# A change to a kernel

A Trainium2 kernel in Tile for eight cores. Each change is traced through the code before it is run; then its result is given, and at the end why.

## The inputs

From the reference program:

~~~python
kernel_name = 'mk_xattn_ffn_d1_seqx_r4_d366f7'
~~~

The reference program's inputs, by name, type and shape, before any split over the cores:

~~~text
x: bfloat16 [2, 1024, 256]
ctx_1024: bfloat16 [2, 77, 256]
L0_xattn_ln_m_g: bfloat16 [256]
L0_xattn_ln_m_b: bfloat16 [256]
L0_xattn_ln_l_g: bfloat16 [256]
L0_xattn_ln_l_b: bfloat16 [256]
L0_xattn_Wq: bfloat16 [256, 1024]
L0_xattn_Wkv: bfloat16 [256, 2048]
L0_xattn_Wout: bfloat16 [1024, 256]
L0_ffn_group_centroids: bfloat16 [8, 256]
L0_ffn_expert_centroids: bfloat16 [32, 256]
L0_ffn_bias: bfloat16 [32]
L0_ffn_wg: bfloat16 [32, 256, 512]
L0_ffn_wu: bfloat16 [32, 256, 512]
L0_ffn_wd: bfloat16 [32, 512, 256]
L0_ffn_sg: bfloat16 [256, 512]
L0_ffn_su: bfloat16 [256, 512]
L0_ffn_sd: bfloat16 [512, 256]
~~~

## The kernel

This version passes the check below. Lines that stand in the diff are not repeated here, as marked.

~~~python
from concourse import mybir
import concourse.bass as bass
from concourse.kernels.custom_comms.mesh import tile_mesh_allgather_device, tile_mesh_alltoall_device
BF = mybir.dt.bfloat16
F16 = mybir.dt.float16
F32 = mybir.dt.float32
I32 = mybir.dt.int32
U32 = mybir.dt.uint32
ALU = mybir.AluOpType
ACT = mybir.ActivationFunctionType
AX = mybir.AxisListType
RG = [list(range(8))]
EPS = 1e-5
ALL = ("core_a", "core_b", "hbm")
NK = 1101
# ... lines 16 to 21 stand in the diff
        "L0_ffn_wd": (ALL, None, None),
    }
def kernel(tc, ins, outs):
    nc = tc.nc
    out = outs[0]
    x = ins["x"]
    ctx = ins["ctx_1024"]
    PSUM = bass.MemoryType.PSUM
    with (
        tc.sbuf_pool(name="cst", bufs=1) as cst,
        tc.sbuf_pool(name="big", bufs=1) as big,
        tc.sbuf_pool(name="wk", bufs=3) as wk,
        tc.sbuf_pool(name="sm", bufs=4) as sm,
        tc.tile_pool(name="dr", bufs=1, space=bass.MemoryType.DRAM) as dr,
        tc.tile_pool(name="psS", bufs=2, space=PSUM) as psS,
# ... lines 37 to 48 stand in the diff
        wkv = ins["L0_xattn_Wkv"]
        gbb = cst.tile([128, 4, 2], BF, name="gbb")
# ... lines 51 to 69 stand in the diff
        biasb = cst.tile([128, 32], BF, name="biasb")
        nc.sync.dma_start(out=biasb[:], in_=ins["L0_ffn_bias"][:].unsqueeze(0).to_broadcast([128, 32]))
        wo = big.tile([128, 8, 256], BF, name="wo")
        nc.sync.dma_start(out=wo[:], in_=ins["L0_xattn_Wout"].rearrange("(c p) f -> p c f", p=128))
        sg = big.tile([128, 2, 512], BF, name="sg")
        su = big.tile([128, 2, 512], BF, name="su")
        sd = big.tile([128, 4, 256], BF, name="sd")
        nc.sync.dma_start(out=sg[:], in_=ins["L0_ffn_sg"].rearrange("(c p) f -> p c f", p=128))
        nc.sync.dma_start(out=su[:], in_=ins["L0_ffn_su"].rearrange("(c p) f -> p c f", p=128))
        nc.sync.dma_start(out=sd[:], in_=ins["L0_ffn_sd"].rearrange("(c p) f -> p c f", p=128))
        wg = big.tile([128, 4, 2, 512], BF, name="wg")
        wu = big.tile([128, 4, 2, 512], BF, name="wu")
        wd = big.tile([128, 4, 4, 256], BF, name="wd")
        for e in range(4):
            nc.sync.dma_start(out=wg[:, e], in_=ins["L0_ffn_wg"][e].rearrange("(c p) f -> p c f", p=128))
            nc.sync.dma_start(out=wu[:, e], in_=ins["L0_ffn_wu"][e].rearrange("(c p) f -> p c f", p=128))
            nc.sync.dma_start(out=wd[:, e], in_=ins["L0_ffn_wd"][e].rearrange("(c p) f -> p c f", p=128))
        warm = cst.tile([128, 512], BF, name="warm")
        nc.vector.memset(warm[:], 1.0)
        ones_b = warm[:, 0:128]
        onesf = cst.tile([128, 128], F32, name="onesf")
        nc.gpsimd.memset(onesf[:], 1.0)
        nhalf = cst.tile([128, 16], F32, name="nhalf")
        nc.vector.memset(nhalf[:], -0.5)
        idb = cst.tile([128, 128], BF, name="idb")
        nc.gpsimd.affine_select(out=idb[:], in_=ones_b, compare_op=ALU.is_equal, fill=0.0, base=0, pattern=[[-1, 128]], channel_multiplier=1)
        idf = cst.tile([128, 128], F32, name="idf")
        nc.gpsimd.affine_select(out=idf[:], in_=onesf[:], compare_op=ALU.is_equal, fill=0.0, base=0, pattern=[[-1, 128]], channel_multiplier=1)
        ut = cst.tile([128, 128], BF, name="ut")
# ... lines 99 to 109 stand in the diff
        msk = cst.tile([128, 4, 16], F32, name="msk")
        val = cst.tile([128, 4, 16, 3], F32, name="val")
        part = dr.tile([2048 + 384, 256], BF, name="part")
        zt = big.tile([128, 2048], BF, name="zt")
        def moe_consts():
            nc.gpsimd.iota(tokf[:], [[128, 16]], base=0, channel_multiplier=1, allow_small_or_imprecise_dtypes=True)
            nc.gpsimd.iota(iop[:], [[1, 128], [0, 16]], base=0, channel_multiplier=0, allow_small_or_imprecise_dtypes=True)
            nc.gpsimd.iota(trash[:], [[128, 3]], base=2048, channel_multiplier=1, allow_small_or_imprecise_dtypes=True)
            nc.gpsimd.memset(msk[:], 1.0)
            nc.gpsimd.memset(msk[:, :, 0:1], 0.0)
            nc.gpsimd.memset(val[:], 1.0)
            for e in range(4):
                nc.gpsimd.tensor_copy(val[:, e, :, 0], tokf[:])
            nc.gpsimd.memset(zt[:], 0.0)
# ... lines 124 to 212 stand in the diff
            nk = 128 if c < 8 else 77
            ps = psS.tile([128, 2, 512], F32, name="ps")
            for h in range(2):
                nc.tensor.matmul(ps[:nk, h, :], lhsT=kT[b][64 * h:64 * h + 64, c * 128:c * 128 + nk], rhs=qT[b][64 * h:64 * h + 64, qb * 512:(qb + 1) * 512], start=True, stop=True)
            pe = wk.tile([128, 2, 512], BF, name="pe", bufs=4)
            nc.scalar.activation(out=pe[:nk], in_=ps[:nk], func=ACT.Exp, scale=0.125)
            pes[i] = pe
        def mix(i):
            blk, c = divmod(i, 9)
            b, qb = divmod(blk, 2)
            nk = 128 if c < 8 else 77
            if c == 0:
                pos[blk] = [psO.tile([128, 4, 65], F32, name=f"po{h}") for h in range(2)]
            po = pos[blk]
            pe = pes.pop(i)
            for h in range(2):
                for q in range(4):
                    nc.tensor.matmul(po[h][:, q, :], lhsT=pe[:nk, h, q * 128:(q + 1) * 128], rhs=vs[b][:nk, c, h, :], start=(c == 0 and q == 0), stop=(c == 8), skip_group_check=True)
            if c < 8:
# ... lines 232 to 240 stand in the diff
            nc.vector.tensor_copy(oT[b][:, qb * 512:(qb + 1) * 512], pt[:])
        oA = [big.tile([128, 8, 128], BF, name=f"oA{b}") for b in range(2)]
        x1 = [big.tile([128, 256], F32, name=f"x1{b}") for b in range(2)]
        xfT = big.tile([128, 2, 256], BF, name="xfT")
        cT = cst.tile([128, 2, 40], F32, name="cT")
        xall = dr.tile([2048, 256], BF, name="xall")
        gl = [big.tile([128, 8, 4], F32, name=f"gl{b}") for b in range(2)]
        def centroids():
            cf = sm.tile([40, 256], F32, name="cf")
            cs = sm.tile([40, 1], F32, name="cs")
            cm = sm.tile([40, 1], F32, name="cm")
            cq = sm.tile([40, 256], F32, name="cq")
            nc.vector.tensor_copy(cf[:], cen[:])
            nc.vector.scalar_tensor_tensor(out=cq[:], in0=cf[:], scalar=1.0, in1=cf[:], op0=ALU.mult, op1=ALU.mult, accum_out=cs[:])
            nc.vector.tensor_reduce(out=cm[:], in_=cf[:], axis=AX.X, op=ALU.add)
            nc.vector.tensor_scalar(out=cs[:], in0=cs[:], scalar1=1e-24, scalar2=None, op0=ALU.max)
            nc.vector.tensor_scalar(out=cm[:], in0=cm[:], scalar1=1.0 / 256, scalar2=None, op0=ALU.mult)
            rc = sm.tile([40, 1], F32, name="crc")
            nc.gpsimd.tensor_tensor(out=rc[:], in0=cs[:], in1=nhalf[:40, 0:1], op=ALU.pow)
            nc.vector.tensor_scalar(out=cf[:], in0=cf[:], scalar1=cm[:], scalar2=rc[:], op0=ALU.subtract, op1=ALU.mult)
            pc = psM.tile([128, 2, 40], F32, name="pm", tag="pm")
# ... lines 262 to 275 stand in the diff
            nc.vector.bn_stats(out=st[:], in_=x1[b][:])
            pt = psM.tile([128, 2, 128], F32, name="pm", tag="pm")
            for h in range(2):
# ... lines 279 to 355 stand in the diff
        gaf = val[:, :, :, 1]
        selb = big.tile([128, 4, 16], BF, name="selb")
        nc.vector.tensor_scalar(out=selb[:], in0=gaf, scalar1=0.0, scalar2=None, op0=ALU.is_gt)
        sb2 = selb[:].rearrange("p e c -> p (e c)")
        inc = big.tile([128, 64], F32, name="inc")
        nc.vector.tensor_tensor_scan(out=inc[:], data0=msk[:].rearrange("p e c -> p (e c)"), data1=sb2, initial=0.0, op0=ALU.mult, op1=ALU.add)
        exc = big.tile([128, 64], BF, name="exc")
        nc.vector.tensor_tensor(out=exc[:], in0=inc[:], in1=sb2, op=ALU.subtract)
        pp = psM.tile([128, 64], F32, name="pm", tag="pm")
        nc.tensor.matmul(pp[:], lhsT=ut[:], rhs=sb2, start=True, stop=False)
        nc.tensor.matmul(pp[:], lhsT=ones_b, rhs=exc[:], start=False, stop=True)
        pen = big.tile([128, 64], F32, name="pen")
        nc.vector.tensor_scalar(out=pen[:], in0=sb2, scalar1=-4096.0, scalar2=4096.0, op0=ALU.mult, op1=ALU.add)
        posi = big.tile([128, 64], I32, name="posi")
        nc.vector.tensor_tensor(out=posi[:], in0=pp[:], in1=pen[:], op=ALU.add)
        loi = big.tile([128, 64], I32, name="loi")
        nc.vector.tensor_scalar(out=loi[:], in0=posi[:], scalar1=127, scalar2=None, op0=ALU.bitwise_and)
        lof = big.tile([128, 4, 16], F16, name="lof")
        nc.vector.tensor_copy(lof[:].rearrange("p e c -> p (e c)"), loi[:])
        hii = big.tile([128, 64], I32, name="hii")
        nc.vector.tensor_scalar(out=hii[:], in0=posi[:], scalar1=7, scalar2=None, op0=ALU.logical_shift_right)
        hif = big.tile([128, 64, 1], F32, name="hif")
        nc.vector.tensor_copy(hif[:, :, 0], hii[:])
        ob = big.tile([128, 64, 3, 3], F16, name="ob")
        vf = val[:].rearrange("p e c f -> p (e c) f")
        gidx = big.tile([128, 4, 3], I32, name="gidx")
        tr = big.tile([128, 4, 3], F32, name="tr")
        sidx = big.tile([128, 4, 3], I32, name="sidx")
        inf = big.tile([128, 4, 3, 3], F32, name="inf")
        xg = [big.tile([128, 3, 256], BF, name=f"xg{e}") for e in range(4)]
        NS = (128, 128, 64)
        def index(e):
            oa = wk.tile([128, 128, 16], F16, name="oa", bufs=2)
            nc.vector.tensor_tensor(out=oa[:], in0=iop[:], in1=lof[:, e, :].unsqueeze(1).to_broadcast([128, 128, 16]), op=ALU.is_equal)
            if e == 0:
                for j in range(3):
                    nc.vector.scalar_tensor_tensor(out=ob[:, :, j, :], in0=hif[:].to_broadcast([128, 64, 3]), scalar=float(j), in1=vf, op0=ALU.is_equal, op1=ALU.mult)
            pi = psM.tile([128, 3, 3], F32, name="pm", tag="pm")
            for c in range(16):
                nc.tensor.matmul(pi[:], lhsT=oa[:, :, c], rhs=ob[:, e * 16 + c], start=(c == 0), stop=(c == 15))
            nc.vector.tensor_copy(gidx[:, e], pi[:, :, 0])
            for j in range(3):
                n = NS[j]
                nc.gpsimd.indirect_dma_start(out=xg[e][:n, j, :], out_offset=None, in_=xall[:], in_offset=bass.IndirectOffsetOnAxis(ap=gidx[:n, e, j:j + 1].bitcast(U32), axis=0))
# ... lines 400 to 469 stand in the diff
~~~

## The check

Each version is built for the chip and then run in the instruction-level simulator with its race detector on. The run must end, and the outputs must be finite and agree with the reference within bounds. A version can fail by a data race, a semaphore race, a deadlock, NaN or inf, wrong values, a read of memory that it has not written, or a refusal by the build. The simulator fills memory that was never written with NaN and refuses most reads of bytes that still belong to an earlier tile. Tile gives a tile its slot at its first write; tiles of one tag take their slots in the order in which the code first writes them, while other ready work may be reordered; a deadlock over slots is found when the kernel is built.

## Change 1, to the kernel above

~~~diff
--- before.py
+++ after.py
@@ -16,6 +16,7 @@
 CAP = 320
 def input_shard_spec():
     return {
+        "x": (None, ALL, None),
         "L0_xattn_Wq": (None, ALL),
         "L0_ffn_wg": (ALL, None, None),
         "L0_ffn_wu": (ALL, None, None),
@@ -37,12 +38,11 @@
         tc.tile_pool(name="psO", bufs=1, space=PSUM) as psO,
         tc.tile_pool(name="psM", bufs=2, space=PSUM) as psM,
     ):
-        xs = [[big.tile([128, 4, 256], BF, name=f"xs{b}{g}") for g in range(2)] for b in range(2)]
+        xs = big.tile([128, 2, 256], BF, name="xs")
+        for b in range(2):
+            (nc.sync, nc.scalar)[b].dma_start(out=xs[:, b, :], in_=x[b])
+        pid = nc.sync.partition_id()
         xc = [big.tile([77, 256], BF, name=f"xc{b}") for b in range(2)]
-        def load_x(eng, b, g):
-            eng.dma_start(out=xs[b][g][:], in_=x[b, 512 * g:512 * g + 512, :].rearrange("(t p) f -> p t f", p=128))
-        load_x(nc.sync, 0, 0)
-        pid = nc.sync.partition_id()
         wq = big.tile([128, 2, 128], BF, name="wq")
         wk_ = big.tile([128, 2, 128], BF, name="wk_")
         wv = big.tile([128, 2, 128], BF, name="wv")
@@ -51,19 +51,13 @@
         GB = ["ln_l_g", "ln_l_b", "ln_m_g", "ln_m_b"]
         for i in range(2):
             nc.scalar.dma_start(out=gbb[:, i, :], in_=ins["L0_xattn_" + GB[i]].rearrange("(c p) -> p c", p=128))
+        nc.sync.dma_start(out=wk_[:], in_=wkv[:, bass.ds(pid * 128, 128)].rearrange("(c p) f -> p c f", p=128))
         nc.scalar.dma_start(out=wq[:], in_=ins["L0_xattn_Wq"].rearrange("(c p) f -> p c f", p=128))
-        nc.sync.dma_start(out=wk_[:], in_=wkv[:, bass.ds(pid * 128, 128)].rearrange("(c p) f -> p c f", p=128))
-        load_x(nc.scalar, 0, 1)
         nc.sync.dma_start(out=wv[:], in_=wkv[:, bass.ds(pid * 128 + 1024, 128)].rearrange("(c p) f -> p c f", p=128))
-        nc.scalar.dma_start(out=xc[0][:], in_=ctx[0])
+        for b in range(2):
+            nc.sync.dma_start(out=xc[b][:], in_=ctx[b])
         for i in range(2, 4):
-            nc.scalar.dma_start(out=gbb[:, i, :], in_=ins["L0_xattn_" + GB[i]].rearrange("(c p) -> p c", p=128))
-        load_x(nc.sync, 1, 0)
-        load_x(nc.sync, 1, 1)
-        nc.sync.dma_start(out=xc[1][:], in_=ctx[1])
-        xr = [big.tile([128, 256], BF, name=f"xr{b}") for b in range(2)]
-        for b in range(2):
-            nc.sync.dma_start(out=xr[b][:], in_=x[b, bass.ds(pid * 128, 128), :])
+            nc.sync.dma_start(out=gbb[:, i, :], in_=ins["L0_xattn_" + GB[i]].rearrange("(c p) -> p c", p=128))
         cen = cst.tile([40, 256], BF, name="cen")
         nc.sync.dma_start(out=cen[0:8, :], in_=ins["L0_ffn_group_centroids"][:, :])
         nc.sync.dma_start(out=cen[8:40, :], in_=ins["L0_ffn_expert_centroids"][:, :])
@@ -99,11 +93,6 @@
         nc.gpsimd.affine_select(out=ut[:], in_=ones_b, compare_op=ALU.is_gt, fill=0.0, base=0, pattern=[[1, 128]], channel_multiplier=-1)
         actw = cst.tile([128, 1], F32, name="actw")
         nc.scalar.activation(out=actw[:], in_=nhalf[:, 0:1], func=ACT.Exp)
-        def warm_pe(n):
-            pw = psS.tile([128, 2, 512], F32, name="ps")
-            for i in range(n):
-                nc.tensor.matmul(pw[:, 0, :], lhsT=warm[:, 0:128], rhs=warm[:], start=True, stop=True)
-        warm_pe(12)
         tokf = cst.tile([128, 16], F32, name="tokf")
         iop = cst.tile([128, 128, 16], F16, name="iop")
         trash = cst.tile([128, 3], F32, name="trash")
@@ -124,89 +113,146 @@
             for i in range(2):
                 nc.sync.dma_start(out=part[i * 1024:(i + 1) * 1024, :].rearrange("(p a) f -> p (a f)", p=128), in_=zt[:])
             nc.sync.dma_start(out=part[2048:2432, :].rearrange("(p a) f -> p (a f)", p=128), in_=zt[:, 0:768])
-        latT = [big.tile([128, 2, NK], BF, name=f"latT{b}") for b in range(2)]
+        lt = [big.tile([128, 2, 128], BF, name=f"lt{b}") for b in range(2)]
+        latT = [big.tile([128, 8, 2, 128], BF, name=f"latT{b}") for b in range(2)]
+        latC = [big.tile([128, 2, 77], BF, name=f"latC{b}") for b in range(2)]
         qT = [big.tile([128, 1024], BF, name=f"qT{b}") for b in range(2)]
         kT = [big.tile([128, NK], BF, name=f"kT{b}") for b in range(2)]
         vs = [big.tile([128, 9, 2, 65], BF, name=f"vs{b}") for b in range(2)]
         for b in range(2):
             nc.gpsimd.memset(vs[b][:, :, :, 64:65], 1.0)
         gb = cst.tile([128, 4, 2], F32, name="gb")
-        nc.gpsimd.tensor_copy(gb[:, 0:2], gbb[:, 0:2])
-        def stats(xsrc, nt, np_, c1, c0, tag):
-            st = sm.tile([128, 2, 6], F32, name="st" + tag)
-            mv = sm.tile([128, 2, 2], F32, name="mv" + tag)
-            for t in range(nt):
-                nc.vector.bn_stats(out=st[:np_, t], in_=xsrc(t))
-            for t in range(nt):
-                nc.vector.bn_aggr(out=mv[:np_, t], in_=st[:np_, t])
-            vv = sm.tile([128, 2], F32, name="vv" + tag)
-            nc.vector.tensor_scalar(out=vv[:np_, :nt], in0=mv[:np_, :nt, 1], scalar1=c1, scalar2=c0, op0=ALU.mult, op1=ALU.add)
-            rs = sm.tile([128, 2], F32, name="rs" + tag)
-            nc.gpsimd.tensor_tensor(out=rs[:np_, :nt], in0=vv[:np_, :nt], in1=nhalf[:np_, :nt], op=ALU.pow)
-            return mv, rs
-        def prep(b):
-            fast = b == 0
+        nc.vector.tensor_copy(gb[:, 0:2], gbb[:, 0:2])
+        class Norm:
+            def __init__(self, xsrc, nt, np_, c1, c0, tag):
+                self.a = (xsrc, np_, c1, c0)
+                self.st = sm.tile([128, 4, 6], F32, name="st" + tag)
+                self.mv = sm.tile([128, 4, 2], F32, name="mv" + tag)
+                self.vv = sm.tile([128, 4], F32, name="vv" + tag)
+                self.rs = sm.tile([128, 4], F32, name="rs" + tag)
+            def stat(self, *ts):
+                xsrc, n, c1, c0 = self.a
+                for t in ts:
+                    nc.vector.bn_stats(out=self.st[:n, t], in_=xsrc(t))
+            def rstd(self, t0, t1):
+                xsrc, n, c1, c0 = self.a
+                for t in range(t0, t1):
+                    nc.vector.bn_aggr(out=self.mv[:n, t], in_=self.st[:n, t])
+                nc.vector.tensor_scalar(out=self.vv[:n, t0:t1], in0=self.mv[:n, t0:t1, 1], scalar1=c1, scalar2=c0, op0=ALU.mult, op1=ALU.add)
+                nc.gpsimd.tensor_tensor(out=self.rs[:n, t0:t1], in0=self.vv[:n, t0:t1], in1=nhalf[:n, t0:t1], op=ALU.pow)
+            def zed(self, t):
+                xsrc, n, c1, c0 = self.a
+                z = wk.tile([128, 256], BF, name="z", bufs=6)
+                nc.vector.tensor_scalar(out=z[:n], in0=xsrc(t), scalar1=self.mv[:n, t, 0:1], scalar2=self.rs[:n, t:t + 1], op0=ALU.subtract, op1=ALU.mult)
+                return z
+        def flip(pt, z, np_=128):
+            for h in range(2):
+                nc.tensor.transpose(pt[:, h, 0:np_], z[:np_, h * 128:(h + 1) * 128], idb[:np_, :np_])
+        def aff(eng, dst, src, i0, h):
+            if eng is nc.scalar:
+                nc.scalar.activation(out=dst, in_=src, func=ACT.Identity, scale=gb[:, i0, h:h + 1], bias=gb[:, i0 + 1, h:h + 1])
+            else:
+                nc.vector.tensor_scalar(out=dst, in0=src, scalar1=gb[:, i0, h:h + 1], scalar2=gb[:, i0 + 1, h:h + 1], op0=ALU.mult, op1=ALU.add)
+        def bank(tag):
+            if tag == "pm":
+                return psM.tile([128, 512], F32, name="pm", tag="pm")
+            return psO.tile([128, 512], F32, name="pj", tag=tag)
+        def qk_mm(b, w, g, tag="pm"):
+            pp = bank(tag)
+            for h in range(2):
+                nc.tensor.matmul(pp[:], lhsT=w[:, h, :], rhs=latT[b][:, 4 * g:4 * g + 4, h, :], start=(h == 0), stop=(h == 1))
+            return pp
+        def q_cp(eng, b, g, pp):
+            (nc.scalar.copy if eng is nc.scalar else nc.vector.tensor_copy)(out=qT[b][:, 512 * g:512 * g + 512], in_=pp[:])
+        def k_cp(b, g, pp):
+            nc.vector.tensor_copy(kT[b][:, 512 * g:512 * g + 512], pp[:])
+        def v_mm(b, g, tag="pm"):
+            pv = bank(tag)
+            for t in range(4):
+                for h in range(2):
+                    nc.tensor.matmul(pv[:, t * 128:(t + 1) * 128], lhsT=latT[b][:, g * 4 + t, h, :], rhs=wv[:, h, :], start=(h == 0), stop=(h == 1))
+            return pv
+        def v_cp(b, g, pv):
+            nc.vector.tensor_copy(vs[b][:, g * 4:g * 4 + 4, :, 0:64], pv[:].rearrange("p (t h d) -> p t h d", t=4, h=2))
+        def c_lat(b, z):
+            pt = psM.tile([128, 2, 512], BF, name="pm", tag="pm")
+            flip(pt, z, 77)
+            for h in range(2):
+                aff(nc.vector, latC[b][:, h, :], pt[:, h, 0:77], 2, h)
+        def c_kv(b):
+            pp = psM.tile([128, 512], F32, name="pm", tag="pm")
+            for h in range(2):
+                nc.tensor.matmul(pp[:, 0:77], lhsT=wk_[:, h, :], rhs=latC[b][:, h, :], start=(h == 0), stop=(h == 1))
+            pv = psM.tile([128, 512], F32, name="pm", tag="pm")
+            for h in range(2):
+                nc.tensor.matmul(pv[:77, 0:128], lhsT=latC[b][:, h, :], rhs=wv[:, h, :], start=(h == 0), stop=(h == 1))
+            nc.vector.tensor_copy(kT[b][:, 1024:NK], pp[:, 0:77])
+            nc.vector.tensor_copy(vs[b][:77, 8, :, 0:64], pv[:77, 0:128].rearrange("p (h d) -> p h d", h=2))
+        def warm_pe(n, pool=None):
+            if pool is psS:
+                fill = psS.tile([128, 2, 512], F32, name="ps")[:, 0, :]
+            else:
+                fill = psO.tile([128, 512], F32, name="fill", tag="po1")[:]
+            for i in range(n):
+                nc.tensor.matmul(fill, lhsT=warm[:, 0:128], rhs=warm[:], start=True, stop=True)
+        nrm = [Norm(lambda t, b=b: xs[:, b, :], 1, 128, 1.0 + EPS, EPS * EPS, f"x{b}") for b in range(2)]
+        nrc = [Norm(lambda t, b=b: xc[b][:], 1, 77, 1.0, EPS, f"c{b}") for b in range(2)]
+        def lead():
+            for b in range(2):
+                nrm[b].stat(0)
+                nrm[b].rstd(0, 1)
+            for b in range(2):
+                pt = psM.tile([128, 2, 512], BF, name="pm", tag="pm")
+                flip(pt, nrm[b].zed(0))
+                if b == 0:
+                    warm_pe(9)
+                for h in range(2):
+                    aff((nc.vector, nc.scalar)[h], lt[b][:, h, :], pt[:, h, 0:128], 0, h)
+                tile_mesh_allgather_device(tc, latT[b][:], lt[b][:], "R p h f -> S p R h f", replica_groups=RG)
+            nrc[0].stat(0)
+            nrc[0].rstd(0, 1)
+            nrc[1].stat(0)
+            nrc[1].rstd(0, 1)
+            nc.vector.tensor_copy(gb[:, 2:4], gbb[:, 2:4])
+            zc = nrc[0].zed(0)
+            pk = qk_mm(0, wk_, 0)
+            pq = qk_mm(0, wq, 0)
+            pk1 = qk_mm(0, wk_, 1, "po0")
+            k_cp(0, 0, pk)
+            q_cp(nc.scalar, 0, 0, pq)
+            k_cp(0, 1, pk1)
+            return zc
+        def rest0(zc):
+            v_cp(0, 0, v_mm(0, 0, "po1"))
+            yield
+            v_cp(0, 1, v_mm(0, 1))
+            yield
+            c_lat(0, zc)
+            yield
+            c_kv(0)
+            yield
+            q_cp(nc.vector, 0, 1, qk_mm(0, wq, 1))
+            yield
+        def prep1():
+            zc = nrc[1].zed(0)
             for g in range(2):
-                sr = []
-                for t2 in range(2):
-                    sr.append(stats(lambda t: xs[b][g][:, 2 * t2 + t, :], 2, 128, 1.0 + EPS, EPS * EPS, f"x{b}{g}"))
+                k_cp(1, g, qk_mm(1, wk_, g))
+                yield
+                if g == 0:
+                    q_cp(nc.vector, 1, g, qk_mm(1, wq, g))
                     yield
-                pt = psM.tile([128, 2, 512], BF, name="pm", tag="pm")
-                for t in range(4):
-                    mv, rs = sr[t // 2]
-                    z = wk.tile([128, 256], BF, name="z", bufs=4)
-                    nc.vector.tensor_scalar(out=z[:], in0=xs[b][g][:, t, :], scalar1=mv[:, t % 2, 0:1], scalar2=rs[:, t % 2:t % 2 + 1], op0=ALU.subtract, op1=ALU.mult)
-                    for h in range(2):
-                        nc.tensor.transpose(pt[:, h, t * 128:(t + 1) * 128], z[:, h * 128:(h + 1) * 128], idb[:])
-                    if t == 1:
-                        yield
+                v_cp(1, g, v_mm(1, g))
                 yield
-                for h in range(2):
-                    dst = latT[b][:, h, g * 512:(g + 1) * 512]
-                    if fast and g == 0 and h == 1:
-                        nc.scalar.activation(out=dst, in_=pt[:, h, :], func=ACT.Identity, scale=gb[:, 0, h:h + 1], bias=gb[:, 1, h:h + 1])
-                    else:
-                        nc.vector.tensor_scalar(out=dst, in0=pt[:, h, :], scalar1=gb[:, 0, h:h + 1], scalar2=gb[:, 1, h:h + 1], op0=ALU.mult, op1=ALU.add)
-                yield
-                for (w, dst) in ((wk_, kT[b]), (wq, qT[b])):
-                    pp = psM.tile([128, 512], F32, name="pm", tag="pm")
-                    for h in range(2):
-                        nc.tensor.matmul(pp[:], lhsT=w[:, h, :], rhs=latT[b][:, h, g * 512:(g + 1) * 512], start=(h == 0), stop=(h == 1))
-                    if fast and g == 0 and w is wq:
-                        nc.scalar.copy(out=dst[:, g * 512:(g + 1) * 512], in_=pp[:])
-                    else:
-                        nc.vector.tensor_copy(dst[:, g * 512:(g + 1) * 512], pp[:])
-                    yield
-                pv = psM.tile([128, 4, 128], F32, name="pm", tag="pm")
-                for t in range(4):
-                    for h in range(2):
-                        nc.tensor.matmul(pv[:, t, :], lhsT=latT[b][:, h, g * 512 + t * 128:g * 512 + (t + 1) * 128], rhs=wv[:, h, :], start=(h == 0), stop=(h == 1))
-                nc.vector.tensor_copy(vs[b][:, g * 4:g * 4 + 4, :, 0:64], pv[:].rearrange("p t (h d) -> p t h d", h=2))
-                yield
-            if fast:
-                nc.gpsimd.tensor_copy(gb[:, 2:4], gbb[:, 2:4])
-            mv, rs = stats(lambda t: xc[b][:], 1, 77, 1.0, EPS, f"c{b}")
-            z = wk.tile([128, 256], BF, name="z", bufs=4)
-            nc.vector.tensor_scalar(out=z[:77], in0=xc[b][:], scalar1=mv[:77, 0, 0:1], scalar2=rs[:77, 0:1], op0=ALU.subtract, op1=ALU.mult)
-            yield
-            pt = psM.tile([128, 2, 512], BF, name="pm", tag="pm")
-            for h in range(2):
-                nc.tensor.transpose(pt[:, h, 0:77], z[:77, h * 128:(h + 1) * 128], idb[:77, :77])
-            for h in range(2):
-                nc.vector.tensor_scalar(out=latT[b][:, h, 1024:NK], in0=pt[:, h, 0:77], scalar1=gb[:, 2, h:h + 1], scalar2=gb[:, 3, h:h + 1], op0=ALU.mult, op1=ALU.add)
-            yield
-            pp = psM.tile([128, 512], F32, name="pm", tag="pm")
-            for h in range(2):
-                nc.tensor.matmul(pp[:, 0:77], lhsT=wk_[:, h, :], rhs=latT[b][:, h, 1024:NK], start=(h == 0), stop=(h == 1))
-            nc.vector.tensor_copy(kT[b][:, 1024:NK], pp[:, 0:77])
-            pv = psM.tile([128, 4, 128], F32, name="pm", tag="pm")
-            for h in range(2):
-                nc.tensor.matmul(pv[:77, 0, :], lhsT=latT[b][:, h, 1024:NK], rhs=wv[:, h, :], start=(h == 0), stop=(h == 1))
-            nc.vector.tensor_copy(vs[b][:77, 8, :, 0:64], pv[:77, 0, :].rearrange("p (h d) -> p h d", h=2))
+            c_lat(1, zc)
+            yield
+            c_kv(1)
+            yield
+            q_cp(nc.vector, 1, 1, qk_mm(1, wq, 1))
             yield
         oT = [big.tile([128, 1024], BF, name=f"oT{b}") for b in range(2)]
         pes = {}
         pos = {}
+        ons = {}
         def score(i):
             blk, c = divmod(i, 9)
             b, qb = divmod(blk, 2)
@@ -232,9 +278,11 @@
                 return
             on = wk.tile([128, 4, 2, 64], BF, name="on")
             for h in range(2):
-                rc = sm.tile([128, 4, 1], F32, name="rc")
-                nc.vector.reciprocal(out=rc[:], in_=po[h][:, :, 64:65])
-                nc.vector.tensor_tensor(out=on[:, :, h, :], in0=po[h][:, :, 0:64], in1=rc[:].to_broadcast([128, 4, 64]), op=ALU.mult)
+                nc.vector.tensor_tensor(out=on[:, :, h, :], in0=po[h][:, :, 0:64], in1=po[h][:, :, 64:65].to_broadcast([128, 4, 64]), op=ALU.divide)
+            ons[blk] = on
+        def close(blk):
+            b, qb = divmod(blk, 2)
+            on = ons[blk]
             pt = psM.tile([128, 512], BF, name="pm", tag="pm")
             for q in range(4):
                 nc.tensor.transpose(pt[:, q * 128:(q + 1) * 128], on[:, q].rearrange("p h d -> p (h d)"), idb[:])
@@ -262,14 +310,20 @@
             for h in range(2):
                 nc.tensor.transpose(pc[:, h, :], cf[:, h * 128:(h + 1) * 128], idf[:40, :40])
             nc.vector.tensor_copy(cT[:], pc[:])
-        rexp = []
         def post(b):
+            late = b == 1
             tile_mesh_alltoall_device(tc, oA[b][:], oT[b][:], "R p (S f) -> S p R f", replica_groups=RG)
+            if late:
+                warm_pe(9)
             yield
             px = psM.tile([128, 256], F32, name="pm", tag="pm")
             for r in range(8):
                 nc.tensor.matmul(px[:], lhsT=oA[b][:, r, :], rhs=wo[:, r, :], start=(r == 0), stop=(r == 7))
-            nc.vector.tensor_tensor(out=x1[b][:], in0=px[:], in1=xr[b][:], op=ALU.add)
+                if r == 3:
+                    yield
+            nc.vector.tensor_tensor(out=x1[b][:], in0=px[:], in1=xs[:, b, :], op=ALU.add)
+            if late:
+                warm_pe(3)
             yield
             st = sm.tile([128, 6], F32, name="st1")
             mv = sm.tile([128, 2], F32, name="mv1")
@@ -279,77 +333,83 @@
                 nc.tensor.transpose(pt[:, h, :], x1[b][:, h * 128:(h + 1) * 128], idf[:])
             nc.vector.bn_aggr(out=mv[:], in_=st[:])
             av = sm.tile([128, 3], F32, name="av")
-            ra = sm.tile([128, 1], F32, name="ra")
             nc.vector.tensor_scalar(out=av[:, 0:1], in0=mv[:, 1:2], scalar1=EPS, scalar2=None, op0=ALU.add)
-            nc.vector.reciprocal(out=ra[:], in_=av[:, 0:1])
-            nc.vector.scalar_tensor_tensor(out=av[:, 1:2], in0=mv[:, 1:2], scalar=256.0, in1=ra[:], op0=ALU.mult, op1=ALU.mult)
-            nc.vector.tensor_scalar(out=av[:, 1:2], in0=av[:, 1:2], scalar1=1e-24, scalar2=None, op0=ALU.max)
-            rn = sm.tile([128, 3], F32, name="rn")
+            nc.vector.tensor_scalar(out=av[:, 2:3], in0=mv[:, 1:2], scalar1=1e-24, scalar2=1e-24 * EPS, op0=ALU.mult, op1=ALU.add)
+            nc.vector.scalar_tensor_tensor(out=av[:, 1:2], in0=mv[:, 1:2], scalar=256.0, in1=av[:, 2:3], op0=ALU.mult, op1=ALU.max)
+            rn = sm.tile([128, 2], F32, name="rn")
             nc.gpsimd.tensor_tensor(out=rn[:, 0:2], in0=av[:, 0:2], in1=nhalf[:, 0:2], op=ALU.pow)
             xT32 = sm.tile([128, 2, 128], F32, name="xT32")
             nc.vector.tensor_copy(xT32[:], pt[:])
+            if late:
+                warm_pe(3)
             yield
             psc = psM.tile([128, 40], F32, name="pm", tag="pm")
             for h in range(2):
                 nc.tensor.matmul(psc[:], lhsT=xT32[:, h, :], rhs=cT[:, h, :], start=(h == 0), stop=(h == 1))
-            xb = sm.tile([128, 256], BF, name="xb")
-            nc.vector.tensor_scalar(out=xb[:], in0=x1[b][:], scalar1=mv[:, 0:1], scalar2=rn[:, 0:1], op0=ALU.subtract, op1=ALU.mult)
-            nc.vector.tensor_tensor(out=rn[:, 2:3], in0=rn[:, 0:1], in1=rn[:, 1:2], op=ALU.mult)
-            tile_mesh_allgather_device(tc, xall[b * 1024:(b + 1) * 1024, :], xb[:], "R p f -> S (R p) f", replica_groups=RG)
-            yield
-            es = sm.tile([128, 8, 4], F32, name="es")
-            ef = es[:].rearrange("p g e -> p (g e)")
-            nc.vector.scalar_tensor_tensor(out=ef, in0=psc[:, 8:40], scalar=rn[:, 2:3], in1=biasb[:], op0=ALU.mult, op1=ALU.add)
+            if late:
+                warm_pe(2)
             g8 = sm.tile([128, 8], F32, name="g8")
             nc.vector.max(out=g8[:], in_=psc[:, 0:8])
             pn = sm.tile([128, 8, 1], F32, name="pn")
             nc.vector.tensor_scalar(out=pn[:, :, 0], in0=psc[:, 0:8], scalar1=g8[:, 3:4], scalar2=-1e9, op0=ALU.is_lt, op1=ALU.mult)
+            xb = sm.tile([128, 256], BF, name="xb")
+            nc.vector.tensor_scalar(out=xb[:], in0=x1[b][:], scalar1=mv[:, 0:1], scalar2=rn[:, 0:1], op0=ALU.subtract, op1=ALU.mult)
+            tile_mesh_allgather_device(tc, xall[b * 1024:(b + 1) * 1024, :], xb[:], "R p f -> S (R p) f", replica_groups=RG)
+            yield
+            es = sm.tile([128, 8, 4], F32, name="es")
+            ef = es[:].rearrange("p g e -> p (g e)")
+            nc.vector.scalar_tensor_tensor(out=ef, in0=psc[:, 8:40], scalar=rn[:, 1:2], in1=biasb[:], op0=ALU.mult, op1=ALU.add)
             nc.vector.tensor_tensor(out=es[:], in0=es[:], in1=pn[:].to_broadcast([128, 8, 4]), op=ALU.add)
-            yield
             m8 = sm.tile([128, 8], F32, name="m8")
             nc.vector.max(out=m8[:], in_=ef)
             dd = sm.tile([128, 32], F32, name="dd")
             nc.vector.tensor_scalar(out=dd[:], in0=ef, scalar1=m8[:, 0:1], scalar2=-69.0, op0=ALU.subtract, op1=ALU.max)
+            yield
+            ptb = psM.tile([128, 2, 128], BF, name="pm", tag="pm")
+            for h in range(2):
+                nc.tensor.transpose(ptb[:, h, :], xb[:, h * 128:(h + 1) * 128], idb[:])
+            nc.vector.tensor_copy(xfT[:, :, b * 128:(b + 1) * 128], ptb[:])
+            yield
             ee = sm.tile([128, 32], F32, name="ee")
-            rexp.append(nc.scalar.activation(out=ee[:], in_=dd[:], func=ACT.Exp))
+            nc.scalar.activation(out=ee[:], in_=dd[:], func=ACT.Exp)
             ssum = sm.tile([128, 1], F32, name="ssum")
             gu = sm.tile([128, 32], F32, name="gu")
             nc.vector.scalar_tensor_tensor(out=gu[:], in0=ef, scalar=m8[:, 3:4], in1=ee[:], op0=ALU.is_ge, op1=ALU.mult, accum_out=ssum[:])
             gt = sm.tile([128, 32], F32, name="gt")
-            nc.vector.reciprocal(out=ssum[:], in_=ssum[:])
-            nc.vector.tensor_scalar(out=gt[:], in0=gu[:], scalar1=ssum[:], scalar2=None, op0=ALU.mult)
+            nc.vector.tensor_scalar(out=gt[:], in0=gu[:], scalar1=ssum[:], scalar2=None, op0=ALU.divide)
             tile_mesh_alltoall_device(tc, gl[b][:], gt[:], "R p (S f) -> S p R f", replica_groups=RG)
             yield
-            ptb = psM.tile([128, 2, 128], BF, name="pm", tag="pm")
-            for h in range(2):
-                nc.tensor.transpose(ptb[:, h, :], xb[:, h * 128:(h + 1) * 128], idb[:])
-            nc.vector.tensor_copy(xfT[:, :, b * 128:(b + 1) * 128], ptb[:])
-            yield
         LAG = 2
-        p0 = prep(0)
-        p1 = prep(1)
+        p1 = prep1()
         q0 = post(0)
         q1 = post(1)
         def step(gen, n=1):
             for _ in range(n):
                 next(gen, None)
-        step(p0, 8)
+        ET = mybir.EngineType
+        order = tc.manual_schedule(engines={ET.PE, ET.Activation, ET.DVE, ET.Pool})
+        order.__enter__()
+        warm_pe(7)
+        r0 = rest0(lead())
         for i in range(36 + LAG):
             if i < 36:
                 score(i)
-            if i < 4:
-                step(p0, 3)
-                if i == 3:
-                    step(p0, 20)
-                    centroids()
-                    moe_consts()
-            elif i < 18:
-                step(p1, 2)
             if i >= LAG:
                 mix(i - LAG)
-            if i >= 18 + LAG:
+            if i >= 1:
+                step(r0)
+            if i >= 6 and i % 2 == 0:
+                step(p1)
+            if i == 7:
+                moe_consts()
+            if i == 15:
+                centroids()
+            if i >= 1 + LAG and (i - 1 - LAG) % 9 == 8:
+                close((i - 1 - LAG) // 9)
+            if i == 18 + LAG or i >= 24:
                 step(q0)
         step(q0, 20)
+        close(3)
         step(q1, 20)
         for b in range(2):
             nc.vector.tensor_copy(val[:, :, b * 8:b * 8 + 8, 1], gl[b][:].rearrange("p r e -> p e r"))
@@ -400,70 +460,75 @@
             nc.vector.tensor_copy(inf[:, e], pi[:])
             nc.vector.scalar_tensor_tensor(out=tr[:, e], in0=inf[:, e, :, 2], scalar=0.0, in1=trash[:], op0=ALU.is_equal, op1=ALU.mult)
             nc.vector.tensor_tensor(out=sidx[:, e], in0=tr[:, e], in1=inf[:, e, :, 0], op=ALU.add)
-        def shared():
-            py = psO.tile([128, 2, 256], F32, name="py", tag="po0")
-            shT = big.tile([128, 4, 256], BF, name="shT")
-            for hc in range(4):
-                pg = psS.tile([128, 2, 512], F32, name="ps")
-                for i, w in enumerate((sg, su)):
-                    for h in range(2):
-                        nc.tensor.matmul(pg[:, i, 0:256], lhsT=w[:, h, hc * 128:(hc + 1) * 128], rhs=xfT[:, h, :], start=(h == 0), stop=(h == 1))
-                sl = wk.tile([128, 256], BF, name="sl")
-                si = nc.scalar.activation(out=sl[:], in_=pg[:, 0, 0:256], func=ACT.Silu)
-                tc.add_manual_dep(si.ins, rexp[1].ins.name, mybir.DependencyInfo(mybir.DependencyClass.NoSync, mybir.DependencyReason.DATA), reason="one table load")
-                nc.vector.tensor_tensor(out=shT[:, hc, :], in0=sl[:], in1=pg[:, 1, 0:256], op=ALU.mult)
-            for b in range(2):
-                for hc in range(4):
-                    nc.tensor.matmul(py[:, b, :], lhsT=shT[:, hc, b * 128:(b + 1) * 128], rhs=sd[:, hc, :], start=(b == 0 and hc == 0), stop=(b == 1 and hc == 3), skip_group_check=True)
-            for b in range(2):
-                nc.vector.tensor_tensor(out=x1[b][:], in0=py[:, b, :], in1=x1[b][:], op=ALU.add)
-        def expert(e):
-            xgT = wk.tile([128, 2, 320], BF, name="xgT", bufs=2)
+        xgT = {}
+        hT = {}
+        def up(w0, w1, rhs, n, out, hc):
+            pg = psS.tile([128, 2, 512], F32, name="ps")
+            for i, w in enumerate((w0, w1)):
+                for h in range(2):
+                    nc.tensor.matmul(pg[:, i, 0:n], lhsT=w[:, h, hc * 128:(hc + 1) * 128], rhs=rhs[:, h, :], start=(h == 0), stop=(h == 1))
+            sl = wk.tile([128, 320], BF, name="sl")
+            nc.scalar.activation(out=sl[:, 0:n], in_=pg[:, 0, 0:n], func=ACT.Silu)
+            nc.vector.tensor_tensor(out=out[:, hc, :], in0=sl[:, 0:n], in1=pg[:, 1, 0:n], op=ALU.mult)
+        def turn(e):
+            xgT[e] = wk.tile([128, 2, 320], BF, name="xgT", bufs=2)
             ptx = psM.tile([128, 2, 320], BF, name="pm", tag="pm")
             for j in range(3):
                 n = NS[j]
                 for h in range(2):
                     nc.tensor.transpose(ptx[:, h, j * 128:j * 128 + n], xg[e][:n, j, h * 128:(h + 1) * 128], idb[:n, :n])
-            nc.vector.tensor_copy(xgT[:], ptx[:])
-            hT = wk.tile([128, 4, 320], BF, name="hT", bufs=2)
-            for hc in range(4):
-                pg = psS.tile([128, 2, 512], F32, name="ps")
-                for i, w in enumerate((wg, wu)):
-                    for h in range(2):
-                        nc.tensor.matmul(pg[:, i, 0:320], lhsT=w[:, e, h, hc * 128:(hc + 1) * 128], rhs=xgT[:, h, :], start=(h == 0), stop=(h == 1))
-                sl = wk.tile([128, 320], BF, name="sle")
-                nc.scalar.activation(out=sl[:], in_=pg[:, 0, 0:320], func=ACT.Silu)
-                nc.vector.tensor_tensor(out=hT[:, hc, :], in0=sl[:], in1=pg[:, 1, 0:320], op=ALU.mult)
+            nc.vector.tensor_copy(xgT[e][:], ptx[:])
+            hT[e] = wk.tile([128, 4, 320], BF, name="hT", bufs=2)
+        def upe(e, hc):
+            up(wg[:, e], wu[:, e], xgT[e], 320, hT[e], hc)
+        def down(e):
             prev = []
             for j in range(3):
                 n = NS[j]
                 pyy = psO.tile([128, 256], F32, name="pyy", tag=f"po{j % 2}")
                 for hc in range(4):
-                    nc.tensor.matmul(pyy[:n], lhsT=hT[:, hc, j * 128:j * 128 + n], rhs=wd[:, e, hc, :], start=(hc == 0), stop=(hc == 3))
+                    nc.tensor.matmul(pyy[:n], lhsT=hT[e][:, hc, j * 128:j * 128 + n], rhs=wd[:, e, hc, :], start=(hc == 0), stop=(hc == 3))
                 yb = wk.tile([128, 256], BF, name="yb", bufs=6)
                 nc.scalar.activation(out=yb[:n], in_=pyy[:n], func=ACT.Copy, scale=inf[:n, e, j, 1:2])
                 d = nc.gpsimd.indirect_dma_start(out=part[:], out_offset=bass.IndirectOffsetOnAxis(ap=sidx[:n, e, j:j + 1].bitcast(U32), axis=0), in_=yb[:n], in_offset=None, compute_op=ALU.add)
                 for p in prev:
                     tc.declare_no_dep(d.ins, p.ins, reason="rows of one expert are distinct")
                 prev.append(d)
+        shT = big.tile([128, 4, 256], BF, name="shT")
         index(0)
+        for hc in range(4):
+            up(sg, su, xfT, 256, shT, hc)
         index(1)
-        shared()
+        py = psO.tile([128, 2, 256], F32, name="py", tag="po0")
+        for b in range(2):
+            for hc in range(4):
+                nc.tensor.matmul(py[:, b, :], lhsT=shT[:, hc, b * 128:(b + 1) * 128], rhs=sd[:, hc, :], start=(b == 0 and hc == 0), stop=(b == 1 and hc == 3), skip_group_check=True)
+        for b in range(2):
+            nc.vector.tensor_tensor(out=x1[b][:], in0=py[:, b, :], in1=x1[b][:], op=ALU.add)
         index(2)
-        expert(0)
+        turn(0)
+        upe(0, 0)
         index(3)
-        expert(1)
-        expert(2)
-        expert(3)
-        ev = big.tile([128, 8, 2, 256], BF, name="ev")
-        tile_mesh_alltoall_device(tc, ev[:], part[0:2048, :], "R (b S p) f -> S p R b f", sizes=dict(b=2, p=128), replica_groups=RG)
-        py = psO.tile([128, 2, 256], F32, name="py", tag="po0")
-        for r in range(8):
-            nc.tensor.matmul(py[:], lhsT=idb[:], rhs=ev[:, r], start=(r == 0), stop=(r == 7))
-        fin = big.tile([128, 2, 256], BF, name="fin")
-        for b in range(2):
-            nc.vector.tensor_tensor(out=fin[:, b, :], in0=py[:, b, :], in1=x1[b][:], op=ALU.add)
-        fa = big.tile([128, 8, 2, 256], BF, name="fa")
-        tile_mesh_allgather_device(tc, fa[:], fin[:], "R p b f -> S p R b f", replica_groups=RG)
-        for b in range(2):
-            nc.sync.dma_start(out=out[b].rearrange("(r p) f -> p r f", p=128), in_=fa[:, :, b])
+        for hc in range(1, 4):
+            upe(0, hc)
+        for e in range(1, 4):
+            turn(e)
+            upe(e, 0)
+            down(e - 1)
+            for hc in range(1, 4):
+                upe(e, hc)
+        down(3)
+        ev = [big.tile([128, 8, 256], BF, name=f"ev{b}") for b in range(2)]
+        fa = [big.tile([128, 8, 256], BF, name=f"fa{b}") for b in range(2)]
+        for b in range(2):
+            tile_mesh_alltoall_device(tc, ev[b][:], part[b * 1024:(b + 1) * 1024, :], "R (S p) f -> S p R f", sizes=dict(p=128), replica_groups=RG)
+        warm_pe(12, psS)
+        for b in range(2):
+            py = psO.tile([128, 256], F32, name="py", tag=f"po{b}")
+            for r in range(8):
+                nc.tensor.matmul(py[:], lhsT=idb[:], rhs=ev[b][:, r], start=(r == 0), stop=(r == 7))
+            fin = wk.tile([128, 256], BF, name="fin")
+            nc.vector.tensor_tensor(out=fin[:], in0=py[:], in1=x1[b][:], op=ALU.add)
+            tile_mesh_allgather_device(tc, fa[b][:], fin[:], "R p f -> S p R f", replica_groups=RG)
+            nc.sync.dma_start(out=out[b].rearrange("(r p) f -> p r f", p=128), in_=fa[b][:])
+        order.__exit__(None, None, None)
~~~

### Trace

1. Hunks in order.
 - Shard spec: `"x": (None, ALL, None)`, so x is [2,128,256] per core.
 - Loads: one `xs` [128,2,256]; `xr` is gone; `wk_`, `xc` and `gbb` loads are reordered.
 - The early `warm_pe` on `ps` is removed.
 - Prep: `Norm`, `flip`, `aff`, `bank`, `lt`, `latT` [128,8,2,128], `latC`, `lead`, `rest0`, `prep1`; tags pm, po0, po1.
 - `mix`: reciprocal plus multiply becomes one divide; `close` is split off.
 - `post`: new yields, fills on po1, changed `av`/`rn`, gate divide.
 - Driver: `tc.manual_schedule` over PE, Activation, DVE and Pool; new step times.
 - Tail: `up`, `turn`, `upe`, `down`; `ev` and `fa` split per b.

2. Input slice. `xs[:, b, :]` takes `x[b]`, [128,256] on both sides. Core r holds rows 128r to 128r+127 of each batch. The gather pattern `"R p h f -> S p R h f"` places rank R at `latT[:, R]`, so columns 512g to 512g+511 of `qT` come from `4 * g:4 * g + 4`. The residual `in1=xs[:, b, :]` has the rows that `xr` had. Order and shape agree.

3. PSUM space. psS holds 2 x 4 KiB = 4 banks, psO po0 and po1 hold 2, psM holds 2, for 8 in all. Every new tile of tags pm, po0 and po1 is at most 2048 bytes per partition: [128,512] F32 is 2048 and [128,2,512] BF is 2048. Nothing grows.

4. Could slots lock under fixed engine order? In `lead`, the two `pt` tiles are read by `aff` before `pk` and `pq` take pm; `pk1` takes po0. At i=1 `v_mm(0, 0, "po1")` follows fills that only PE touches. At i=2 `mix(0)` takes po0 and po1, whose last readers `k_cp(0, 1, pk1)` and `v_cp` come earlier in code. `pe` has 4 slots and at most 3 live (i, i-1, i-2). `z` has 6 slots for 4 tiles. No wait there points forward.

5. Are keys and values written in time? `score(0)` needs `kT[0]` and `qT[0]` columns from `lead`; `score(4)` reads columns 512 on, from `k_cp(0, 1, pk1)`. `rest0` runs v(0,0) at i=1, v(0,1) at 2, c_lat at 3, c_kv at 4 and q(0,1) at 5. `mix(0)` is at i=2, `mix(4)` at 6, `score(8)` at 8, `score(9)` at 9. Batch 1: i=6 k0, 8 q0, 10 v0, 12 k1, 14 v1, 16 c_lat, 18 c_kv, 20 q1. `score(18)`, `score(26)` and `score(27)` come after their writers. Each read has an earlier writer.

6. `close`: the condition gives blocks 0, 1, 2 at i=11, 20, 29, each one trip after the matching `mix` of chunk 8 (i=10, 19, 28). Block 3 is closed after the loop, before `step(q1, 20)`. At i=20 `close(1)` precedes `step(q0)`, so `oT[0]` is complete when the alltoall reads it.

7. `post(0)` steps fall at i=20, 24, 25, 26, 27, 28, 29, 30. `px` stays open across i=24 to 25 with the `yield` at r==3; no pm tile is taken between, since the last `prep1` work is at i=20. `psc` lives from i=27 to 28; `close(2)` takes pm at 29. `centroids()` at 15 precedes `psc`. Pm is not exhausted.

8. Routing arithmetic. Old product: (var+eps)^-1/2 times (256 var/(var+eps))^-1/2, which is (256 var)^-1/2. New `av[:, 1:2]` is max(256 var, 1e-24(var+eps)), raised to -1/2. These are equal, floor included. `scalar=rn[:, 1:2]` uses the new column. The gate divide has its pointer scalar `ssum` in SBUF.

9. The divide in `mix`. Old: `reciprocal(out=rc[:], in_=po[h][:, :, 64:65])`, then a multiply with `in1=rc[:].to_broadcast(...)`, `rc` in SBUF. New: `in0=po[h][:, :, 0:64], in1=po[h][:, :, 64:65].to_broadcast([128, 4, 64]), op=ALU.divide`. `pos[blk]` comes from `psO`, declared `space=PSUM`. Is `in1` a pointer scalar? It is the second tensor operand of `tensor_tensor`, with 4 distinct values per partition broadcast over 64, so it is a tensor input. Both tensor inputs therefore lie in PSUM. The Trainium skill's page on PSUM allows a VectorE instruction at most one tensor input there; with two, the second reads as zeros and the chip reports nothing. Pointer scalars are exempt, which does not cover this operand.

10. Consequence. It is met at `mix(8)`, i=10, h=0, and repeated for all 4 blocks and both heads. Taken literally on the chip, 0:64 would be divided by zero and `on` would hold inf or NaN. A build that enforces the operand rule stops before that. The skill does not say whether the build tests the rule, nor whether the simulator reproduces the zeros. A lenient path would give the right quotient.

11. Other two-input VectorE work: `up` reads `sl` (SBUF) and `pg` (PSUM); the `x1` adds read one PSUM input; `es` reads `psc` with `biasb`. No second case there.

12. Tail. `hT` has 2 slots: `upe(2, 0)` writes `hT[2]` after `down(0)`, the last reader of `hT[0]`, ran in the e=1 trip. `xgT[2]` follows `upe(0, 3)`. The shared `py` on po0 is read into `x1` before `down(0)` takes po0. `ev[b]` reads `part[b * 1024:(b + 1) * 1024]`, and S p matches row 128S+p. Shapes agree with `out[b]`.

13. Dropping `rexp` removes only an ordering hint for the table load; code order now puts the last Exp before the first Silu. The collectives' bodies and `manual_schedule` are not printed.

14. Weighing. Slots, order and arithmetic hold. The one fault found is the doubled PSUM input of the divide, present on every schedule. It is an illegal operand pair, so refusal at the build is the likeliest first failure, with inf or NaN next if it reaches execution. A pass remains possible if neither the build nor the simulator applies the rule.

Verdict before the run: the build refuses it (chance of passing: 42 in 100).

### Result

The version was refused by the build.

~~~text
AssertionError: tensor_tensor: in0 and in1 cannot both be in PSUM; an instruction reads at most one non-scalar input from PSUM (copy one to SBUF first)
~~~

## Trying a fix

Step 9 found it: in the message, `in0` is `po[h][:, :, 0:64]` and `in1` is the broadcast `po[h][:, :, 64:65]`, both `psO` tiles. The former `reciprocal` into `rc` and multiply bring the denominator to SBUF first. No other printed instruction pairs two PSUM tensors.

~~~diff
--- before.py
+++ after.py
@@ -279,5 +279,7 @@
             on = wk.tile([128, 4, 2, 64], BF, name="on")
             for h in range(2):
-                nc.vector.tensor_tensor(out=on[:, :, h, :], in0=po[h][:, :, 0:64], in1=po[h][:, :, 64:65].to_broadcast([128, 4, 64]), op=ALU.divide)
+                rc = sm.tile([128, 4, 1], F32, name="rc")
+                nc.vector.reciprocal(out=rc[:], in_=po[h][:, :, 64:65])
+                nc.vector.tensor_tensor(out=on[:, :, h, :], in0=po[h][:, :, 0:64], in1=rc[:].to_broadcast([128, 4, 64]), op=ALU.mult)
             ons[blk] = on
         def close(blk):
~~~

Each instruction now has one PSUM tensor input, in a form that the passing version used. `rc` costs 32 bytes per partition in each of four slots and is consumed at once, so it cannot lock a slot. The refusal may have hidden a later fault: the fixed engine order around the collectives, whose bodies are not printed, the gate divide or the split tail exchange. Slots and shapes otherwise hold, so a pass is likelier than not. Chance of passing: 77 in 100.

The patched version stopped with an error in the simulator.

~~~text
concourse.bass_interp.WorkerFailure: Worker process crashed during simulation: 1 (exit code 1), 2 (exit code 1), 3 (exit code 1), 4 (exit code 1), 5 (exit code 1), 6 (exit code 1), 7 (exit code 1), 8 (exit code 1)
Worker 1 raised NotImplementedError: DVE TensorScalarPtr wait:S[DVE_88]>=79 out=[dt.float32@gt_921_set:[[32, 128], [1, 32]]] in=[dt.float32@gu_919_set:[[32, 128], [1, 32]], dt.float32@ssum_918_set:[[1, 128], [1, 1]]] op0=AluOpType.divide reverse0=False op1=AluOpType.bypass reverse1=False apply_transpose=False is_tensor_scalar_addr=False is_scalar_tensor_tensor=False is_tensor_tensor_scan=False negate_second_output=False  update:S[DVE_88]++1 layer=timed_kernel: divide has no VectorE implementation on trn2 (neuron-cc rejects it); use GpSimd
(The other workers' errors are in this exception's `raised`, and on stderr.)
~~~

### A second try, on top of the first

The first try's cause was right and its fault is gone, but another one that it hid now shows: the build completes and the simulator stops. The message names a VectorE `divide` with `out` `gt_921`, inputs `gu_919` and `ssum_918`, all float32. That is the change's `nc.vector.tensor_scalar(out=gt[:], in0=gu[:], scalar1=ssum[:], scalar2=None, op0=ALU.divide)` in `post`. The message says that `divide` has no VectorE implementation on trn2 and points to GpSimd. The operands are all in SBUF, so only the operation is wrong. A repair has to scale `gu` by one over `ssum`. The former `reciprocal` and multiply do that on VectorE and leave the Pool queue, which the new fixed order also governs, as it was. The divide in `mix`, the same slip, went with the first patch, and no other `ALU.divide` is printed.

~~~diff
--- before.py
+++ after.py
@@ -379,5 +379,6 @@
             nc.vector.scalar_tensor_tensor(out=gu[:], in0=ef, scalar=m8[:, 3:4], in1=ee[:], op0=ALU.is_ge, op1=ALU.mult, accum_out=ssum[:])
             gt = sm.tile([128, 32], F32, name="gt")
-            nc.vector.tensor_scalar(out=gt[:], in0=gu[:], scalar1=ssum[:], scalar2=None, op0=ALU.divide)
+            nc.vector.reciprocal(out=ssum[:], in_=ssum[:])
+            nc.vector.tensor_scalar(out=gt[:], in0=gu[:], scalar1=ssum[:], scalar2=None, op0=ALU.mult)
             tile_mesh_alltoall_device(tc, gl[b][:], gt[:], "R p (S f) -> S p R f", replica_groups=RG)
             yield
~~~

The two lines are those of the passing version and take no new tile. `ssum` is at least 1, since the largest score contributes exp(0), so its reciprocal is finite. The build has passed, which rules out a slot deadlock found there. What remains includes whatever follows the first gate computation in the simulator: the second batch, the reordered experts and the tail exchange split by batch, with a race or a wrong value as the risk. No such fault is seen. Chance of passing: 85 in 100.

The patched version passed the check.

The run confirms that the two patches together pass the check; the patched version was not run on a chip. They cure both faults for the check. The first patch alone cleared the refusal and left the gate divide; the second was never run without the first. Given up are both merged divides, of attention and of gates. The rest of the change stays, with its fixed order and the separate `close`, and no further `ALU.divide` is printed.

## Why change 1 failed

The rule, stated by the build and also by the Trainium skill's page on PSUM, is that one VectorE instruction takes at most one tensor input from PSUM; pointer scalars are exempt, broadcast slices are not. Before the change `rc`, an `sm` tile in SBUF, kept `po` as the only PSUM input.

The second rule came from the simulator: VectorE on trn2 has no divide, whichever memory the operands are in. The earlier `reciprocal` and multiply in `post` had kept the gates clear of it. Copying the denominator of `mix` to SBUF and keeping the divide would therefore have cured only the first fault.

On a chip. The build refuses this version, so no program exists and nothing reaches a chip.

The trace in hindsight. The forecast was right. Step 9 decided it: it found both tensor operands of the divide in `psO` and rejected the pointer-scalar exemption. Step 10 placed it at `mix(8)`, i=10, and counted 4 blocks with 2 heads, which recounts to 8 such instructions. Its open doubt, whether the build tests the rule, is settled: it does. Its "A lenient path would give the right quotient" was never run, and the simulator's later message, that divide has no VectorE implementation on trn2, speaks against it.

Step 8 checked the memory of the gate divide's scalar but not whether VectorE has the operation, and the first try's run stopped on exactly that. Step 14's "arithmetic hold" was therefore too wide: the formulas agree, but the engine cannot carry out the divide. Its "A pass remains possible if neither the build nor the simulator applies the rule" was false as well, since the gate divide stops the simulator without that rule. Step 13 rested on unprinted collective bodies and scheduler code; the patched version, which keeps both, passed.

To carry over. When a reciprocal and multiply are merged into one VectorE divide, check first that the engine has the operation at all, then which memory each tensor operand lives in: dropping the SBUF intermediate can leave both inputs in PSUM, and a broadcast slice still counts as a tensor input.
